# A change to a kernel

A Trainium2 kernel in raw Bass. Each change is traced through the code before it is run; then its result is given, and at the end why.

## The inputs

The reference program's inputs, by name, type and shape:

~~~text
x: float32 [2, 2048, 512]
ctx_1024: float32 [2, 77, 512]
mask_SxS_ik1: int32 [2048, 2048]
mask_BxS2_ik0: int32 [2, 77]
L0_xattn_q_w: float32 [512, 512]
L0_xattn_q_b: float32 [512]
L0_xattn_k_w: float32 [512, 512]
L0_xattn_k_b: float32 [512]
L0_xattn_v_w: float32 [512, 512]
L0_xattn_v_b: float32 [512]
L0_xattn_o_w: float32 [512, 512]
L0_xattn_o_b: float32 [512]
L0_xattn_cq_w: float32 [512, 512]
L0_xattn_cq_b: float32 [512]
L0_xattn_ck_w: float32 [512, 512]
L0_xattn_ck_b: float32 [512]
L0_xattn_cv_w: float32 [512, 512]
L0_xattn_cv_b: float32 [512]
L0_xattn_co_w: float32 [512, 512]
L0_xattn_co_b: float32 [512]
L0_xattn_lin1_w: float32 [512, 2048]
L0_xattn_lin1_b: float32 [2048]
L0_xattn_lin2_w: float32 [2048, 512]
L0_xattn_lin2_b: float32 [512]
L0_xattn_ln1_g: float32 [512]
L0_xattn_ln1_b: float32 [512]
L0_xattn_ln2_g: float32 [512]
L0_xattn_ln2_b: float32 [512]
L0_xattn_ln3_g: float32 [512]
L0_xattn_ln3_b: float32 [512]
L1_xattn_Wq: float32 [512, 1024]
L1_xattn_bq: float32 [1024]
L1_xattn_Wk: float32 [512, 1024]
L1_xattn_bk: float32 [1024]
L1_xattn_Wv: float32 [512, 1024]
L1_xattn_bv: float32 [1024]
L1_xattn_Wo: float32 [1024, 512]
L1_xattn_bo: float32 [512]
L1_xattn_gamma: float32 [512]
L1_xattn_beta: float32 [512]
~~~

## The kernel

This version passes the check below. Parts that the changes do not touch are left out, as marked.

~~~python
from contextlib import ExitStack
import concourse.bass as bass
from concourse import mybir
F32 = mybir.dt.float32
F32R = mybir.dt.float32r
BF16 = mybir.dt.bfloat16
I32 = mybir.dt.int32
ALU = mybir.AluOpType
ACT = mybir.ActivationFunctionType
AX = mybir.AxisListType
P = 128
B, S, D = 2, 2048, 512
TOK = B * S
# ... lines 14 to 21 left out
KEYS = 512
class Count:
    def __init__(self, sem, step=1, ahead=0):
        self.sem, self.step, self.ahead, self.start = sem, step, ahead, step * ahead
    def done(self, n):
        return n * self.step + self.step * (self.ahead + 1)
# ... lines 28 to 56 left out
def product(pe, out, w, x, first, last):
    pe.matmul(out, w[1], x[0], start=first, stop=False)
# ... lines 59 to 78 left out
    def count(self, name, step=1, ahead=0):
        return Count(self.sem(name), step, ahead)
# ... lines 81 to 84 left out
def tokens_of(m, first, tiles):
    return m[bass.ds(first, tiles * P), :].rearrange("(t p) n -> p t n", p=P)
# ... lines 87 to 125 left out
    st = Stage(nc, ctx, "const")
# ... lines 127 to 139 left out
class Tail:
    def __init__(self, st, tiles, residual, out, bias, gain, shift, minus_half, depth=2, bias_in_product=False):
        assert tiles % depth == 0
        self.depth, self.bias_in_product = depth, bias_in_product
        self.tiles, self.residual, self.out, self.half = tiles, residual, out, minus_half
        self.rows_dram = (bias, gain, shift)
        self.rows = [st.sb(f"row_{n}", [P, D]) for n in ("bias", "gain", "shift")]
# ... lines 147 to 165 left out
    def tile(self, rnd, t):
        return rnd * self.tiles + t, rnd * (self.tiles // self.depth) + t // self.depth, t % self.depth
# ... lines 168 to 170 left out
    def load(self, sp, rnd, t):
        n, k, s = self.tile(rnd, t)
        sp.wait_ge(self.var_done.sem, self.var_done.room(n, self.depth))
        sp.dma_start(self.res[s][:, :], self.residual[bass.ds(n * P, P), :]).then_inc(self.res_in[s].sem, 16)
    def start_dve(self, dve):
        dve.sem_inc(self.var_done.sem, self.var_done.start)
    def store(self, sp, rnd, t):
        n, k, s = self.tile(rnd, t)
        sp.wait_ge(self.finished.sem, self.finished.done(n))
        sp.dma_start(self.out[bass.ds(n * P, P), :], self.y[s][:, :]).then_inc(self.stored[s].sem, 16)
    def run_sync(self, sp, rounds, load_x, parts=1, lead=0):
        def round_of(rnd, left):
            for t in range(self.tiles):
                if t % (self.tiles // parts) == 0:
                    p = t * parts // self.tiles + 1 + lead
                    if left is None or p < left * parts:
                        load_x(rnd * parts + p, p % parts)
                if left != 1 or t + self.depth < self.tiles:
# ... lines 189 to 203 left out
        for c in self.stored:
            sp.wait_ge(c.sem, c.done(rounds * (self.tiles // self.depth) - 1))
# ... lines 206 to 246 left out
def project(nc, psum, ident, x, mask, weights, biases, halves, v_dram, bias_dram, open_max):
# ... lines 248 to 250 left out
    ROUNDS = B * BR
    MT = S // P // ROUNDS
    with ExitStack() as ctx:
        st = Stage(nc, ctx, "project")
# ... lines 255 to 265 left out
        mb = [st.sb(f"bias{j}", [P, S], BF16) for j in range(MT)]
# ... lines 267 to 282 left out
        with nc.Block() as block:
            @block.sync
            def _(sp):
# ... lines 286 to 288 left out
                def load(r):
                    sp.wait_ge(banks.ready, banks.made_before(r, f"xt{KC - 1}"))
                    sp.dma_start(xn[:, :, :], tokens_of(x, r * CH, T)).then_inc(x_in.sem, 16)
                    for m in range(MT):
                        sp.wait_ge(bias_made.sem, bias_made.room(r * MT + m, MT))
                        sp.dma_start(mi[m][:, :], mask[bass.ds((r * MT + m) * P, P), :]).then_inc(mask_in[m].sem, 16)
                def store(r):
                    for m in range(MT):
                        sp.wait_ge(bias_made.sem, bias_made.done(r * MT + m))
                        sp.dma_start(bias_dram[bass.ds((r * MT + m) * P, P), :], mb[m][:, :]).then_inc(bias_out[m].sem, 16)
                    for m, n in enumerate("qk"):
                        for o in range(KC):
                            sp.wait_ge(banks.read_of(f"{n}{o}"), banks.drained(r, f"{n}{o}"))
                        for h in range(2):
                            dst = halves[m][h].rearrange("(c p) s -> p c s", p=P)[
                                :, bass.ds(r // BR * KC, KC), bass.ds(r % BR * CH, CH)]
# ... lines 305 to 350 left out
            def _(act):
                act.wait_ge(biases_in.sem, biases_in.done(2))
                def one(r):
# ... lines 354 to 357 left out
                    for m, n in enumerate("qk"):
                        act.wait_ge(halves_out[m].sem, halves_out[m].room(r, 1))
                        for o in range(KC):
                            act.wait_ge(banks.ready, banks.made(r, f"{n}{o}"))
                            act.activation(out[m][0][:, o, :], banks.bank(f"{n}{o}"), ACT.Identity,
                                                     bias=bcol[m][:, o:o + 1]).then_inc(out_hi.sem, 1)
                rounds(act, one)
            @block.vector
            def _(dve):
# ... lines 367 to 371 left out
                def one(r):
# ... lines 373 to 382 left out
                    for m, n in enumerate("qk"):
# ... lines 384 to 389 left out
                        if m < MT:
                            dve.wait_ge(bias_made.sem, bias_made.done(r * MT + m))
                            dve.tensor_reduce(
                                open_max[:, bass.ds(r * MT + m, 1), :].rearrange("p o k -> p (o k)"),
                                mb[m][:, :].rearrange("p (k s) -> p k s", s=KEYS), AX.X, ALU.max).then_inc(open_made.sem, 1)
                    dve.wait_ge(v_out.sem, v_out.room(r, 1))
                    for t in range(T):
                        dve.wait_ge(banks.ready, banks.made(r, f"v{t}"))
                        dve.tensor_tensor(
                            vo[:, t, :, 0:HD0], banks.bank(f"v{t}").rearrange("p (h d) -> p h d", d=HD0),
                            brow[:, :].rearrange("p (h d) -> p h d", d=HD0), ALU.add).then_inc(banks.read_of(f"v{t}"), 1)
                rounds(dve, one)
def choose_window(nc, psum, ones, open_max, choice):
    NB, NT = S // KEYS, S // P
    with ExitStack() as ctx:
        st = Stage(nc, ctx, "choose")
        is_open = st.sb("is_open", [P, NT * NB])
        rows = st.sb("rows", [P, NB])
        full, empty, which = st.sb("full", [P, NB]), st.sb("empty", [P, NB]), st.sb("which", [P, NB])
        votes, res = st.sb("votes", [P, NB]), st.sb("res", [P, 2])
        place = st.sb("place", [P, NB])
        yes = st.sb("yes", [P, 2])
        step, counted = st.sem("step"), st.sem("counted")
        with nc.Block() as block:
            @block.vector
            def _(dve):
                n = 0
                def link(ins):
                    nonlocal n
                    n += 1
                    ins.then_inc(step, 1)
                    dve.wait_ge(step, n)
                link(dve.tensor_scalar(is_open[:, :], open_max[:, :, :].rearrange("p t k -> p (t k)"), 0.0, None,
                                       ALU.is_equal))
                for k in range(NB):
                    link(dve.memset(place[:, k:k + 1], float(k)))
                dve.wait_ge(counted, 1)
                link(dve.tensor_reduce(rows[:, :], psum[:, 0, 0:NT * NB].rearrange("p (t k) -> p k t", k=NB),
                                       AX.X, ALU.add))
                link(dve.tensor_scalar(full[:, :], rows[:, :], float(S), None, ALU.is_equal))
                link(dve.tensor_scalar(empty[:, :], rows[:, :], 0.0, None, ALU.is_equal))
                link(dve.scalar_tensor_tensor(votes[:, :], full[:, :], float(NB), empty[:, :], ALU.mult, ALU.add))
                link(dve.tensor_reduce(res[:, 0:1], votes[:, :], AX.X, ALU.add))
                link(dve.tensor_scalar(yes[:, 0:1], res[:, 0:1], float(2 * NB - 1), None, ALU.is_equal))
                link(dve.tensor_tensor(which[:, :], full[:, :], place[:, :], ALU.mult))
                link(dve.tensor_reduce(res[:, 1:2], which[:, :], AX.X, ALU.add))
                link(dve.tensor_tensor(yes[:, 1:2], res[:, 1:2], yes[:, 0:1], ALU.mult))
                link(dve.tensor_copy(choice[:, :], yes[0:1, :]))
            @block.tensor
            def _(pe):
                pe.wait_ge(step, 1)
                pe.matmul(psum[:, 0, 0:NT * NB], ones[:, :], is_open[:, :], start=True, stop=True).then_inc(counted, 1)
def attend(nc, psum, ident, halves, v_dram, bias_dram, att_dram, sums_dram, blocks, first):
    NK = blocks * KEYS
    G = 4
    NT = S // P
    TG = G // blocks
    HU = 2 if blocks == 1 else 1
    KT = KEYS // P
    U = G * HU
    SETS = 2 if blocks == 1 else 1
    NS = HU * NT * blocks
    N = SETS * NS
    WS, HEADS = NS // U, SETS * HU
    ROUNDS = B * H0 // HEADS
    HV = HD0 + 1
    PLACES = 16 if blocks == 1 else 8
    QW = TG * P
    MV = 2 * HD0
    SCORE, EXP, TURN = (17, 12, 9) if blocks == 1 else (10, 6, 5)
    assert N % PLACES == 0 and N // G % 4 == 0 and N // U % 2 == 0
    SCALE = float(HD0) ** -0.5
    TOFS, OOFS = 4, 6
    with ExitStack() as ctx:
        st = Stage(nc, ctx, f"attend{blocks}")
        bias = st.sb("bias", [P, NT, NK], BF16)
        v = st.sb("v", [P, NK // P, B, H0 * HV])
        kst, qst = ([[st.sb(f"{n}{m}{u}", [P, width], F32R) for u in range(HU)] for m in range(SETS)]
                    for n, width in (("k", NK), ("q", S)))
        pr = st.sb("weights", [P, PLACES, KEYS])
        pt = [[st.sb(f"weights_t{s}{u}", [P, G, KEYS]) for u in range(HU)] for s in range(2)]
        mx = st.sb("max", [P, 4, G])
        gmx = st.sb("group_max", [P, 4])
# ... lines 473 to 479 stand in the diff
        masked = st.count("masked", ahead=4)
        group_max = st.count("group_max_done")
        shifted = st.count("shift_done")
        exped = st.count("exp_done")
        turned = st.count("transposed", ahead=PLACES)
        moved = st.count("transposed_moved", ahead=2)
        summed = st.count("summed", ahead=max(2 * G, N // U * G))
        ones_set = st.count("ones_set")
        v_here = [st.count(f"v_of_head{m}", HU) for m in range(SETS)]
        taken = st.count("sums_taken", ahead=2)
        stored = [st.count(f"stored{m}", 32 * HU, 1) for m in range(SETS)]
        def place(n):
            m, k = n // NS, n % NS
            return (m, k % U // G, k // U * G + k % G, 0) if blocks == 1 else (m, 0, k // G, k % G)
        with nc.Block() as block:
            @block.sync
            def _(sp):
                def load(i, m):
                    sp.wait_ge(scored.sem, scored.room(i * N + ((m + 1) * NS - 1), N))
                    for u in range(HU):
                        row = i * (HEADS * HD0) + (m * HU + u) * HD0
                        for part in range(4):
                            rows = slice(part * HD0, (part + 1) * HD0)
                            sp.dma_start(kst[m][u][rows, :].bitcast(F32), halves[1][part % 2][
                                bass.ds(row, HD0), bass.ds(first * KEYS, NK)]).then_inc(kq_in[m].sem, 16)
                            sp.dma_start(qst[m][u][rows, :].bitcast(F32), halves[0][part // 2][
                                bass.ds(row, HD0), :]).then_inc(kq_in[m].sem, 16)
                def store(i, m):
                    sp.wait_ge(taken.sem, taken.done(i * (N // U) + ((m + 1) * WS - 1)))
                    for u in range(HU):
                        head = i * HEADS + (m * HU + u)
                        sp.dma_start(att_dram[bass.ds(head * HD0, HD0), :],
# ... lines 512 to 523 stand in the diff
                    for m in range(SETS):
                        load(i + 1, m)
                        store(i, m)
                for m in range(SETS):
                    store(ROUNDS - 1, m)
                for m in range(SETS):
                    sp.wait_ge(stored[m].sem, stored[m].done(ROUNDS - 1))
            @block.tensor
            def _(pe):
# ... lines 533 to 539 stand in the diff
                        pe.wait_ge(kq_in[m].sem, kq_in[m].done(i))
                    pe.wait_ge(masked.sem, masked.room(i * N + n, 4))
                    pe.matmul(psum[:, n % 4, :], qst[m][u][:, qt * P:(qt + 1) * P],
                                        kst[m][u][:, kb * KEYS:(kb + 1) * KEYS], start=True, stop=True).then_inc(scored.sem, 1)
                def turn(i, n):
                    pe.wait_ge(exped.sem, exped.done(i * N + n))
                    pe.wait_ge(moved.sem, moved.room(i * N + n, 2))
                    for c in range(KT):
                        last = pe.transpose(psum[:, TOFS + n % 2, c * P:(c + 1) * P],
                                            pr[:, n % PLACES, c * P:(c + 1) * P], ident[:, :])
                    last.then_inc(turned.sem, 1)
                def weigh(i, n):
                    w, k, m = n // U, n % U, n // NS
                    if n % NS == 0:
                        pe.wait_ge(v_here[m].sem, v_here[m].done(i))
                    if k == 0:
                        pe.wait_ge(moved.sem, moved.done(i * N + n + (U - 1)))
                        pe.wait_ge(taken.sem, taken.room(i * (N // U) + w, 2))
                    if k % HU:
                        return
                    j = k // HU
                    tiles = 1 if blocks == 1 else KT
                    for c in range(tiles):
                        for u in range(HU):
                            last = pe.matmul(psum[u * MV:(u + 1) * MV, OOFS + w % 2, 0:QW],
                                             vh[m][u][:, j * tiles + c, :], pt[w % 2][u][:, j, c * P:c * P + QW],
                                             start=j == 0 and c == 0, stop=j == G - 1 and c == tiles - 1)
                    last.then_inc(summed.sem, 1)
                def one(i, more):
                    for n in range(N):
                        if n + SCORE < N or more:
                            score(i + (n + SCORE) // N, (n + SCORE) % N)
                        if n + TURN < N or more:
                            turn(i + (n + TURN) // N, (n + TURN) % N)
                        weigh(i, n)
                for n in range(SCORE):
                    score(0, n)
                for n in range(TURN):
                    turn(0, n)
                with pe.Fori(0, ROUNDS - 1) as i:
                    one(i, True)
                one(ROUNDS - 1, False)
            @block.scalar
            def _(act):
                act.sem_inc(moved.sem, moved.start)
                def exp(i, n):
                    j = n % G
                    act.wait_ge(shifted.sem, shifted.done(i * (N // G) + n // G))
                    bias_of = neg[:, n // G % 4, j:j + 1] if blocks == 1 else neg[:, n // G % 4, 0:1]
                    act.activation(pr[:, n % PLACES, :], pr[:, n % PLACES, :], ACT.Exp, bias=bias_of,
                                   scale=SCALE).then_inc(exped.sem, 1)
                def move(i, n):
                    j, w, u = n % G, n // U, n % U // G
                    act.wait_ge(turned.sem, turned.done(i * N + n))
                    act.wait_ge(summed.sem, summed.room(i * (N // U * G) + (w * G + (G - 1)), 2 * G))
                    res = psum[:, TOFS + n % 2, :]
                    if blocks == 1:
                        act.activation(pt[w % 2][u][:, :, j * P:(j + 1) * P], res.rearrange("p (c q) -> p c q", q=P),
                                       ACT.Copy).then_inc(moved.sem, 1)
                    else:
                        act.activation(pt[w % 2][u][:, j, :], res, ACT.Copy).then_inc(moved.sem, 1)
                def one(i, more):
                    for n in range(N):
                        if n + TURN < N or more:
                            move(i + (n + TURN) // N, (n + TURN) % N)
                        if n + EXP < N or more:
                            exp(i + (n + EXP) // N, (n + EXP) % N)
                for n in range(EXP):
                    exp(0, n)
                for n in range(TURN):
                    move(0, n)
                with act.Fori(0, ROUNDS - 1) as i:
                    one(i, True)
                one(ROUNDS - 1, False)
            @block.gpsimd
            def _(pool):
                for m in range(SETS):
                    pool.sem_inc(stored[m].sem, stored[m].start)
# ... lines 618 to 624 stand in the diff
                        pool.sem_inc(passed, 1)
                        for u in range(HU):
                            pool.tensor_copy(vh[m][u][:, :, 0:HD0], v[:, :, :, :].rearrange("p t b n -> p t (b n)")[
                                :, :, bass.ds(i * (HEADS * HV) + (m * HU + u) * HV, HD0)]).then_inc(v_here[m].sem, 1)
            @block.vector
# ... lines 630 to 636 stand in the diff
                    dve.wait_ge(turned.sem, turned.room(i * N + n, PLACES))
                    dve.sem_inc(passed, 1)
                    dve.tensor_tensor_reduce(
                        pr[:, n % PLACES, :], psum[:, n % 4, :], bias[:, qt, kb * KEYS:(kb + 1) * KEYS], 1.0,
                        -3.0e38, ALU.add, ALU.max, mx[:, n // G % 4, n % G:n % G + 1]).then_inc(masked.sem, 1)
                    if n % G == G - 1:
                        g, p = i * (N // G) + n // G, n // G % 4
                        dve.wait_ge(masked.sem, masked.done(i * N + n))
                        if blocks == 1:
                            dve.tensor_scalar(neg[:, p, :], mx[:, p, :], -SCALE, None, ALU.mult).then_inc(shifted.sem, 1)
                        else:
                            dve.tensor_reduce(gmx[:, p:p + 1], mx[:, p, :], AX.X, ALU.max).then_inc(group_max.sem, 1)
                            dve.wait_ge(group_max.sem, group_max.done(g))
                            dve.tensor_scalar(neg[:, p, 0:1], gmx[:, p:p + 1], -SCALE, None, ALU.mult).then_inc(shifted.sem, 1)
                def take(i, n):
                    w, m = n // U, n // NS
                    if w % WS == 0:
                        dve.wait_ge(stored[m].sem, stored[m].room(i, 1))
                    dve.wait_ge(summed.sem, summed.done(i * (N // U * G) + (w * G + (G - 1))))
                    dve.tensor_copy(ao[m][:, w % WS * QW:(w % WS + 1) * QW], psum[0:HU * MV, OOFS + w % 2, 0:QW]).then_inc(
                        taken.sem, 1)
                def one(i, more):
                    for n in range(N):
                        if n + SCORE < N or more:
                            mask(i + (n + SCORE) // N, (n + SCORE) % N)
# ... lines 662 to 668 stand in the diff
def invert_sums(nc, sums_dram, inverse_dram, weight_jobs):
    with ExitStack() as ctx:
        st = Stage(nc, ctx, "invert")
        rows = st.sb("sums", [P, B * H0 * S // P])
        moved, inverted = st.count("moved", 16), st.count("inverted")
        splitter = Splitter(st, weight_jobs)
        assert len(weight_jobs) <= splitter.SLOTS
        def flat(m):
            return m.rearrange("h (c q) -> (h c) q", q=B * H0 * S // P)
        with nc.Block() as block:
            @block.sync
            def _(sp):
                sp.dma_start(rows[:, :], flat(sums_dram)).then_inc(moved.sem, 16)
                splitter.sync(sp)
                sp.wait_ge(inverted.sem, inverted.done(0))
                sp.dma_start(flat(inverse_dram), rows[:, :]).then_inc(moved.sem, 16)
                sp.wait_ge(moved.sem, moved.done(1))
            @block.scalar
            def _(act):
                splitter.scalar(act)
            @block.vector
            def _(dve):
                dve.wait_ge(moved.sem, moved.done(0))
                dve.reciprocal(rows[:, :], rows[:, :]).then_inc(inverted.sem, 1)
                splitter.vector(dve)
def join(nc, psum, consts, att_dram, sums_dram, inverse_dram, x, out, weight, bias, gain, shift):
    ident, half = consts
    T = 4
    CH = T * P
    ROUNDS = TOK // CH
    HT = P // HD0
    with ExitStack() as ctx:
        st = Stage(nc, ctx, "join")
        w = st.halves("w", [P, KC, D])
        invert_sums(nc, sums_dram, inverse_dram, [(rows_of(weight)[:, j:j + 2, :], w[0][:, j:j + 2, :], w[1][:, j:j + 2, :])
                                     for j in range(0, KC, 2)])
        raw, inv = ([st.sb(f"{n}{u}", [P, KC, CH]) for u in range(2)] for n in ("att", "inverse"))
        quo = st.sb("quotient", [P, KC, CH])
        at = [st.halves(f"att_t{s}", [P, KC, CH]) for s in range(2)]
        tail = Tail(st, 2 * T, x, out, bias, gain, shift, half, depth=4, bias_in_product=True)
        one_row, bias_row = st.sb("one_row", [1, P], F32R), st.halves("bias_row", [1, D])
        bias_split, one_set = st.sem("bias_row_split"), st.sem("one_row_set")
        banks = st.banks(psum, [f"y{u}{t}" for u in range(2) for t in range(T)])
        a_in = [st.count(f"att_in{u}", 16 * (1 + HT)) for u in range(2)]
        divided = st.count("divided", ahead=2 * KC)
        at_hi = st.count("att_t_hi", ahead=KC)
        split = st.count("att_t_split", ahead=1)
        with nc.Block() as block:
            @block.sync
            def _(sp):
                RB = ROUNDS // B
                def load(r, u):
                    sp.wait_ge(divided.sem, divided.room(r * KC + (KC - 1), 2 * KC))
                    cols = bass.ds(r % RB * CH, CH)
                    sp.dma_start(raw[u][:, :, :], att_dram.rearrange("(c p) q -> p c q", p=P)[
                        :, bass.ds(r // RB * KC, KC), cols]).then_inc(a_in[u].sem, 16)
                    for h in range(HT):
                        sp.dma_start(inv[u][h * HD0:(h + 1) * HD0, :, :], inverse_dram.rearrange(
                            "(c h) q -> h c q", h=HT)[h, bass.ds(r // RB * KC, KC), cols].partition_broadcast(
                                HD0)).then_inc(a_in[u].sem, 16)
                tail.run_sync(sp, ROUNDS // 2, load, parts=2, lead=2)
            @block.tensor
            def _(pe):
                pe.sem_inc(banks.ready, len(banks.names))
                for sem in banks.read:
                    pe.sem_inc(sem, 1)
                pe.wait_ge(bias_split, 2)
                pe.wait_ge(one_set, 1)
                with pe.Fori(0, ROUNDS // 2) as k:
                    for u in range(2):
                        for t in range(T):
                            pe.wait_ge(banks.read_of(f"y{u}{t}"), banks.free(k, f"y{u}{t}"))
                            for n, h in enumerate(bias_row):
                                pe.matmul(banks.bank(f"y{u}{t}"), one_row[:, :], h[:, :], start=n == 0, stop=False)
                            for c in range(KC):
                                if t == 0:
                                    pe.wait_ge(split.sem, split.done(k * 2 * KC + (u * KC + c)))
                                last = product(pe, banks.bank(f"y{u}{t}"),
                                               [h[:, c, t * P:(t + 1) * P] for h in at[u]],
                                               [h[:, c, :] for h in w], False, c == KC - 1)
# ... lines 749 to 806 left out
def cross(nc, psum, consts, name, heads, hd, x, context, ctx_mask, wq, bq, wk, bk, wv, bv, wo, bo, gain, shift,
# ... lines 808 to 812 left out
    BR = ROUNDS // B
# ... lines 814 to 822 left out
    with ExitStack() as ctx:
        st = Stage(nc, ctx, name)
        w1, w2 = st.halves("wq", [P, KC, W]), st.halves("wo", [P, NG, D])
        bqc = st.sb("bq", [P, NG])
        kd = st.halves("k", [P, B * NG, HG * CTX])
        vc = st.sb("v", [CTX, B * heads, hd])
        mrow = st.sb("mask_row", [P, B, CTX])
# ... lines 830 to 849 left out
        fixed_in = st.count("bq_in", 16)
# ... lines 851 to 862 left out
        with nc.Block() as block:
            @block.sync
            def _(sp):
                sp.dma_start(bqc[:, :], bq.rearrange("(c p) -> p c", p=P), allow_slow_non_contiguous=True).then_inc(
                    fixed_in.sem, 16)
# ... lines 868 to 872 left out
            def _(pe):
# ... lines 874 to 893 left out
                def score(k):
                    b = (k - 1) // BR
                    for t, g in parts:
                        name = f"s{t}{g}"
                        pe.wait_ge(banks.read_of(name), banks.free(k, name))
                        for m in range(GB):
# ... lines 900 to 902 left out
                            last = product(pe, banks.bank(name)[:, m * HG * CTX:(m + 1) * HG * CTX],
                                           [h[:, o, t * P:(t + 1) * P] for h in qt],
                                           [h[:, bass.ds(b * NG + o, 1), :].rearrange("p o n -> p (o n)")
# ... lines 906 to 946 left out
            def _(act):
                act.wait_ge(fixed_in.sem, fixed_in.done(0))
                def one(k, q, attention, output):
# ... lines 950 to 965 left out
                    if q:
                        for o in range(NG):
                            act.wait_ge(banks.ready, banks.made(k, f"q{o}"))
                            act.activation(qt[0][:, o, :], banks.bank(f"q{o}")[:, 0:CH], ACT.Identity,
                                           bias=bqc[:, o:o + 1]).then_inc(q_hi.sem, 1)
# ... lines 971 to 981 left out
            def _(dve):
                tail.start_dve(dve)
                def shift_scores(k, n):
# ... lines 985 to 991 left out
                    if masked:
                        b = (k - 1) // BR
                        dve.tensor_tensor(part, res, mrow[:, bass.ds(b, 1), :].to_broadcast([P, HB, CTX]),
# ... lines 995 to 1003 left out
                def invert_sum(k, n):
                    t, g = parts[n]
                    m, hs = (k - 1) * NPART + n, slice(g * HB, (g + 1) * HB)
# ... lines 1007 to 1042 left out
            def _(pool):
                tail.start_pool(pool)
                def one(k, q, attention, output):
# ... lines 1046 to 1048 left out
                    if attention:
                        pool.wait_ge(banks.ready, banks.made_before(k, f"o{NG - 1}"))
                        pool.sem_inc(tail.passed, 1)
                        pool.tensor_copy(vb[:, :, :], vc[:, bass.ds((k - 1) // BR * heads, heads), :]).then_inc(
                            v_here.sem, 1)
                        for n, (t, g) in enumerate(parts):
                            hs = slice(g * HB, (g + 1) * HB)
# ... lines 1056 to 1065 left out
def cross_context(nc, psum, ident, name, heads, hd, context, ctx_mask, wk, bk, wv, bv, kd, vc, mrow,
# ... lines 1067 to 1070 left out
    with ExitStack() as ctx:
        st = Stage(nc, ctx, f"{name}_context")
# ... lines 1073 to 1075 left out
        cn = st.sb("c", [CTX, B, D])
        ct = st.sb("ct", [P, KC, B, CTX])
        mi = st.sb("mask", [P, B, CTX], I32)
# ... lines 1079 to 1085 left out
        with nc.Block() as block:
# ... lines 1087 to 1097 left out
            def _(pe):
                pe.wait_ge(loaded, 16 * len(loads))
                for b in range(B):
# ... lines 1101 to 1104 left out
                pe.wait_ge(read, B)
                for o in range(NG):
                    if o >= 2:
                        pe.wait_ge(built, (o - 1) * B * HG)
                    for c in range(KC):
                        last = pe.matmul(psum[:, 2 + o % 2, 0:B * CTX], wks[:, c, o * P:(o + 1) * P],
# ... lines 1111 to 1113 left out
                for b in range(B):
# ... lines 1115 to 1120 left out
            def _(act):
                act.wait_ge(zeroed, 2)
                act.wait_ge(loaded, 16 * len(loads))
                for o in range(NG):
                    act.wait_ge(made, B + o + 1)
                    for b in range(B):
                        for h in range(HG):
                            rows = slice(h * hd, (h + 1) * hd)
                            act.activation(kd[0][rows, b * NG + o, h * CTX:(h + 1) * CTX],
                                           psum[rows, 2 + o % 2, b * CTX:(b + 1) * CTX], ACT.Identity,
                                           bias=bkc[rows, o:o + 1]).then_inc(hi_done, 1)
                splitter.scalar(act)
            @block.vector
            def _(dve):
                dve.wait_ge(zeroed, 2)
                dve.wait_ge(loaded, 16 * len(loads))
                for b in range(B):
# ... lines 1138 to 1141 left out
                for o in range(NG):
                    dve.wait_ge(hi_done, (o + 1) * B * HG)
                    for b in range(B):
                        for h in range(HG):
                            rows = slice(h * hd, (h + 1) * hd)
# ... lines 1147 to 1152 left out
                k = B
                for b in range(B):
                    for g in range(VB):
                        dve.wait_ge(made, B + NG + b * VB + g + 1)
# ... lines 1157 to 1169 left out
def feed(nc, psum, consts, x, w1, b1, w2, b2, gain, shift, out):
# ... lines 1171 to 1176 left out
    with ExitStack() as ctx:
        st = Stage(nc, ctx, "feed")
# ... lines 1179 to 1197 left out
        with nc.Block() as block:
# ... lines 1199 to 1246 left out
            def _(act):
                act.wait_ge(b1_in.sem, b1_in.done(0))
                def one(k, x_t, layers):
                    if layers:
                        for o in range(NF):
                            act.wait_ge(banks.ready, banks.made(k, f"h{o}"))
                            act.wait_ge(h_split.sem, h_split.room((k - 1) * NF + o, NR))
                            act.activation(hf[:, o % NR, :], banks.bank(f"h{o}")[:, 0:CH], ACT.Relu,
                                           bias=b1c[:, o:o + 1]).then_inc(banks.read_of(f"h{o}"), 1)
# ... lines 1256 to 1298 left out
def build(nc, a, out):
    def scratch(name, shape, dt=F32):
        return nc.dram_tensor(name, shape, dt, kind="Internal").ap()
    halves = [scratch(f"{n}_halves", (2, B * D, S)) for n in "qk"]
    v_dram = scratch("v_ones", (TOK, H0 * (HD0 + 1)))
    bias_dram = scratch("mask_bias", (S, S), BF16)
    att_dram, sums_dram, inverse_dram = (scratch(n, (B * k, S)) for n, k in (
# ... lines 1306 to 1310 left out
    with ExitStack() as ctx:
# ... lines 1312 to 1314 left out
        with ExitStack() as inner:
            st = Stage(nc, inner, "window")
            open_max = st.sb("open_max", [P, S // P, S // KEYS])
            choice = st.sb("choice", [1, 2], I32)
            project(nc, psum, ident, x, a["mask_SxS_ik1"], [layer[f"{n}_w"] for n in "qkv"],
                    [layer[f"{n}_b"] for n in "qkv"], halves, v_dram, bias_dram, open_max)
            choose_window(nc, psum, ones, open_max, choice)
            one_block = nc.values_load(choice[:, 0:1], min_val=0, max_val=1)
            block = nc.values_load(choice[:, 1:2], min_val=0, max_val=S // KEYS - 1)
            with nc.If(one_block):
                attend(nc, psum, ident, halves, v_dram, bias_dram, att_dram, sums_dram, 1, block)
            with nc.Else():
                attend(nc, psum, ident, halves, v_dram, bias_dram, att_dram, sums_dram,
                       S // KEYS, 0)
# ... lines 1329 to 1337 left out
def kernel(**inputs):
# ... lines 1339 to 1346 left out
    out = nc.dram_tensor("out", (B, S, D), F32, kind="ExternalOutput").ap()
# ... lines 1348 to 1350 left out
~~~

## The check

Each version is built for the chip and then run in the instruction-level simulator with its race detector on. The run must end, and the outputs must be finite and agree with the reference within bounds. A version can fail by a data race, a semaphore race, a deadlock, NaN or inf, wrong values, a read of memory that it has not written, or a refusal by the build. The simulator fills memory that was never written with NaN and refuses most reads of bytes that still belong to an earlier tile.

## Change 1, to the kernel above

~~~diff
--- before.py
+++ after.py
@@ -473,7 +473,7 @@
         neg = st.sb("neg_max", [P, 4, G])
         vh = [[st.sb(f"v_of_head{m}{u}", [P, NK // P, MV]) for u in range(HU)] for m in range(SETS)]
         ao = [st.sb(f"out{m}", [HU * MV, S]) for m in range(SETS)]
-        fixed_in = st.count("bias_v_in", 16)
+        bias_in, v_in = st.count("bias_in", 16), st.count("v_in", 16)
         passed = st.sem("waits_passed")
         kq_in = [st.count(f"kq_in{m}", 16 * 8 * HU) for m in range(SETS)]
         scored = st.count("scored", ahead=N)
@@ -512,12 +512,15 @@
                                      ao[m][u * MV:u * MV + HD0, :]).then_inc(stored[m].sem, 16)
                         sp.dma_start(sums_dram[bass.ds(head, 1), :],
                                      ao[m][u * MV + HD0:u * MV + HD0 + 1, :]).then_inc(stored[m].sem, 16)
+                def load_bias(tiles):
+                    sp.dma_start(bias[:, tiles, :], bias_dram.rearrange("(t p) s -> p t s", p=P)[
+                        :, tiles, bass.ds(first * KEYS, NK)]).then_inc(bias_in.sem, 16)
+                load_bias(slice(0, G))
                 load(0, 0)
-                sp.dma_start(bias[:, :, :], bias_dram[:, bass.ds(first * KEYS, NK)].rearrange(
-                    "(t p) s -> p t s", p=P)).then_inc(fixed_in.sem, 16)
+                load_bias(slice(G, NT))
                 for b in range(B):
                     sp.dma_start(v[:, :, b, :], v_dram[bass.ds(first * KEYS + b * S, NK), :].rearrange(
-                        "(t p) n -> p t n", p=P)).then_inc(fixed_in.sem, 16)
+                        "(t p) n -> p t n", p=P)).then_inc(v_in.sem, 16)
                 for m in range(1, SETS):
                     load(0, m)
                 with sp.Fori(0, ROUNDS - 1) as i:
@@ -533,7 +536,6 @@
                 pe.sem_inc(scored.sem, scored.start)
                 pe.sem_inc(turned.sem, turned.start)
                 pe.sem_inc(summed.sem, summed.start)
-                pe.wait_ge(fixed_in.sem, fixed_in.done(B))
                 def score(i, n):
                     m, u, qt, kb = place(n)
                     if n % NS == 0:
@@ -618,7 +620,7 @@
                     for u in range(HU):
                         pool.memset(vh[m][u][:, :, HD0:], 1.0).then_inc(ones_set.sem, 1)
                 pool.wait_ge(ones_set.sem, ones_set.done(HEADS - 1))
-                pool.wait_ge(fixed_in.sem, fixed_in.done(B))
+                pool.wait_ge(v_in.sem, v_in.done(B - 1))
                 with pool.Fori(0, ROUNDS) as i:
                     for m in range(SETS):
                         pool.wait_ge(summed.sem, summed.room(i * (N // U * G) + ((m + 1) * WS * G - 1), N // U * G))
@@ -630,7 +632,7 @@
             def _(dve):
                 dve.sem_inc(masked.sem, masked.start)
                 dve.sem_inc(taken.sem, taken.start)
-                dve.wait_ge(fixed_in.sem, fixed_in.done(B))
+                dve.wait_ge(bias_in.sem, bias_in.done(0))
                 def mask(i, n):
                     _, _, qt, kb = place(n)
                     dve.wait_ge(scored.sem, scored.done(i * N + n))
@@ -662,7 +664,10 @@
                         if n % U == U - 1:
                             take(i, n)
                 for n in range(SCORE):
+                    if place(n)[2] == G:
+                        dve.wait_ge(bias_in.sem, bias_in.done(1))
                     mask(0, n)
+                dve.wait_ge(bias_in.sem, bias_in.done(1))
                 with dve.Fori(0, ROUNDS - 1) as i:
                     one(i, True)
                 one(ROUNDS - 1, False)
~~~

### Trace

**Step 1. The hunks in order.**
- Hunk 1: the one semaphore `fixed_in` becomes two, `bias_in` and `v_in`, both with step 16. No buffer changes size.
- Hunk 2 (sync): the single DMA into `bias` becomes two, tiles 0..G-1 before `load(0, 0)` and tiles G..NT-1 after it, both incrementing `bias_in`. The `v` DMAs increment `v_in`.
- Hunk 3 (tensor): the wait on `fixed_in` is removed.
- Hunk 4 (gpsimd): the wait becomes `v_in.done(B - 1)`.
- Hunk 5 (vector): the first wait becomes `bias_in.done(0)`.
- Hunk 6 (vector): the prologue waits for `bias_in.done(1)` before a place whose query tile is G, and again before the loop.

**Step 2. The numbers of the counts.**
`done(n)` returns `n * self.step + self.step * (self.ahead + 1)`. With step 16 and ahead 0, `done(0)` is 16 and `done(1)` is 32. Two DMAs increment `bias_in`, so its final value is 32. Two DMAs (b = 0, 1) increment `v_in`, so `v_in.done(1)` is 32, its full total. The old `fixed_in.done(B)` was 48, the total of three DMAs. Every threshold can be reached.

**Step 3. The operands of the new DMAs.**
With S = 2048 and P = 128, NT is 16. `bias` is [128, 16, NK] in BF16. The source, rearranged to `p t s`, is cut to [128, 4, NK] and then [128, 12, NK], and the destination slices have the same shapes. Dim 0 of the SBUF side carries the partitions, the last dim is contiguous on both sides, and no cast occurs. The source is indexed by a slice and a `bass.ds` after the rearrange, as a three-dim view. Together the slices cover all sixteen tiles, so no byte of `bias` stays unwritten.

**Step 4. Does moving the first bias DMA ahead of `load(0, 0)` cause a stall?**
`load(0, 0)` waits for `scored.room(NS - 1, N)`. The body of `room` is left out. The tensor queue issues `pe.sem_inc(scored.sem, scored.start)` before any score, and that instruction depends on nothing in this hunk. The load stays where it was relative to the credit, and DMAs do not block the queue until they land. No cycle appears.

**Step 5. The removed tensor wait.**
What did PE rely on it for? The score matmul reads `qst` and `kst`, guarded by `kq_in[m].done(i)` at the start of a set. The transpose reads `pr`, guarded by `exped`, which follows `shifted`, which follows the vector engine's masking. The weigh matmul reads `vh`, guarded by `v_here[m].done(i)`. Its producer, gpsimd, copies from `v` only after `v_in` reaches 32, and its ones columns were waited for through `ones_set.done(HEADS - 1)` before that. PE reads neither `bias` nor `v` directly. The removal leaves no unguarded read.

**Step 6. The gpsimd wait.**
`v` is written by two DMAs, and 32 is the sum of both full increments. No subset of them can give 32. This partial count problem therefore cannot arise on `v_in`.

**Step 7. Which tiles does the vector prologue read before its second wait?**
One block: U = 8, HU = 2, N = 128, SCORE = 17. `place` gives the query tile as `k // U * G + k % G`.
- n = 0..3: tiles 0, 1, 2, 3.
- n = 4..7: tiles 0..3 again, for the second head.
- n = 8: tile 4, which equals G, so the wait for 32 precedes it.
- n = 9..15: tiles 5, 6, 7, then 4..7. n = 16: tile 8.

Four blocks: the tile is `k // G`, and SCORE = 10 gives tiles 0, 0, 0, 0, 1, 1, 1, 1, 2, 2. No tile 4 appears, and the wait before `Fori` covers the steady loop. The tile bookkeeping is correct: before the second wait only tiles 0..3 are read, which the first DMA writes.

**Step 8. Does `bias_in >= 16` prove that the first bias DMA has landed?**
The vector queue issues `dve.wait_ge(bias_in.sem, bias_in.done(0))`, value 16. The sync queue issues:
- `load_bias(slice(0, G))`, +16 on `bias_in`;
- `load(0, 0)`, one credit wait and then 8·HU DMAs on `kq_in[0]`;
- `load_bias(slice(G, NT))`, +16 on the same `bias_in`.

Between the two bias DMAs the only wait is on `scored`, which the initial credit from PE meets. It is not a wait on the first DMA's completion. Both bias DMAs may be in flight at once.

Does issue order on one queue save it? The Trainium skill's DMA page says completion is not FIFO per issuing engine. Each DMA is spread over up to 16 engines that each post +1, and two DMAs in flight on one semaphore can fill a count before the earlier one has landed. Both transfers here have 128 partitions, so k = 16. For example, engines 0..14 may post for the first DMA and engine 0 also for the second: the sum is 16 while engine 15's partitions, such as 92, are still unwritten. The increments of either DMA can contribute to the wait for 16.

**Step 9. What would follow from that early pass?**
`mask(0, 0)` waits for `scored`, and so for `kq_in[0]`, then reads `bias[:, 0, ...]`. The `kq_in[0]` DMAs are issued after the first bias DMA, but their completion says nothing about it under the same rule. No other wait before that read is on `bias_in`. So the read of `bias` likely rests on the ambiguous 16, and a race over the bytes may follow from the ambiguous wait.

**Step 10. The later waits on `bias_in`.**
The waits for 32 need all increments of both DMAs, so they are exact. Only the first wait is doubtful. `kq_in[m]` gathers many DMAs, but its wait takes the round's whole total and the next round's `load` first waits on `scored` for a score that PE issues behind that wait, so it does not share the weakness.

**Step 11. Weighing.**
Space, shapes, tile coverage, the removed PE wait and the `v` path hold. The fault is the wait at 16 on `bias_in`, which two unordered DMAs can meet. It stands in the program whatever the actual timing, because no edge orders the second DMA's increments after the wait. A race over the bytes of `bias` would be its consequence, so it ranks second. The forecast is a semaphore race at the vector engine's first `bias_in` wait.

Verdict before the run: it fails with a semaphore race (chance of passing: 8 in 100).

### Result

The version failed with a semaphore race.

~~~text
SemaphoreRace: SP (I-874) increments semaphore 101:attend1_bias_in from 16 to 32 and is not ordered after DVE (I-3406)'s wait for it >= 16, which can be met by SP (I-838) (incremented it to 16) and also by this update: on hardware the wait may pass after either.
~~~

## Trying a fix

Step 8 found this fault. SP's I-838 is the DMA for tiles 0..3, I-874 the one for tiles 4..15, and I-3406 is the wait at `bias_in.done(0)`, 16. The repair must give each bias DMA its own semaphore, so every wait takes one DMA's full total and both loads stay in flight.

~~~diff
--- before.py
+++ after.py
@@ -474,5 +474,5 @@
         vh = [[st.sb(f"v_of_head{m}{u}", [P, NK // P, MV]) for u in range(HU)] for m in range(SETS)]
         ao = [st.sb(f"out{m}", [HU * MV, S]) for m in range(SETS)]
-        bias_in, v_in = st.count("bias_in", 16), st.count("v_in", 16)
+        bias_in, v_in = [st.count(f"bias_in{c}", 16) for c in range(2)], st.count("v_in", 16)
         passed = st.sem("waits_passed")
         kq_in = [st.count(f"kq_in{m}", 16 * 8 * HU) for m in range(SETS)]
@@ -513,10 +513,10 @@
                         sp.dma_start(sums_dram[bass.ds(head, 1), :],
                                      ao[m][u * MV + HD0:u * MV + HD0 + 1, :]).then_inc(stored[m].sem, 16)
-                def load_bias(tiles):
+                def load_bias(c, tiles):
                     sp.dma_start(bias[:, tiles, :], bias_dram.rearrange("(t p) s -> p t s", p=P)[
-                        :, tiles, bass.ds(first * KEYS, NK)]).then_inc(bias_in.sem, 16)
-                load_bias(slice(0, G))
+                        :, tiles, bass.ds(first * KEYS, NK)]).then_inc(bias_in[c].sem, 16)
+                load_bias(0, slice(0, G))
                 load(0, 0)
-                load_bias(slice(G, NT))
+                load_bias(1, slice(G, NT))
                 for b in range(B):
                     sp.dma_start(v[:, :, b, :], v_dram[bass.ds(first * KEYS + b * S, NK), :].rearrange(
@@ -633,5 +633,5 @@
                 dve.sem_inc(masked.sem, masked.start)
                 dve.sem_inc(taken.sem, taken.start)
-                dve.wait_ge(bias_in.sem, bias_in.done(0))
+                dve.wait_ge(bias_in[0].sem, bias_in[0].done(0))
                 def mask(i, n):
                     _, _, qt, kb = place(n)
@@ -666,7 +666,7 @@
                 for n in range(SCORE):
                     if place(n)[2] == G:
-                        dve.wait_ge(bias_in.sem, bias_in.done(1))
+                        dve.wait_ge(bias_in[1].sem, bias_in[1].done(0))
                     mask(0, n)
-                dve.wait_ge(bias_in.sem, bias_in.done(1))
+                dve.wait_ge(bias_in[1].sem, bias_in[1].done(0))
                 with dve.Fori(0, ROUNDS - 1) as i:
                     one(i, True)
~~~

Each of the two bias semaphores receives one increment of 16 and is waited for at 16, so no other update can meet either wait. Tiles 0..3 are covered by the first wait and tiles 4..15 by the second, before `n = 8` or before the loop. The patch adds one semaphore per `attend` call and no buffer. The remaining risks are the semaphore total, which rests on left-out lines, and an ordering that the removed PE wait supplied; both look small. Chance of passing: 90 in 100.

The patched version passed the check.

The pass confirms that separate counts remove the reported race and that nothing else fails the check; the patched version was not run on a chip. The patch cures the fault and keeps the split and both bias DMAs in flight, for one more semaphore per `attend` call. The try's "must" is too strong, because another place for a repair is the sync queue: a wait for 16 on the shared semaphore before `load_bias(slice(G, NT))` would order the second increment, but holds up the DMAs behind it.

## Why change 1 failed

The Trainium skill's DMA page gives the rule: the engines of a DMA post their +1s independently, so one semaphore shared by two DMAs in flight can reach a count before the earlier DMA has landed. In the passing kernel the tensor, gpsimd and vector queues each waited on `fixed_in` for the sum of all three DMAs.

Whether a chip would read stale `bias` bytes is not shown (not run). The page reports stale bytes for trn2 in another program, but here `mask(0, 0)` also waits for `scored`, and so for the later `kq_in[0]` DMAs, whose increments land only after earlier writes of the same SDMA engines.

The trace in hindsight. The forecast was right, by the real cause, and step 8 decided it.

Step 7 is false in one number, "N = 128": `NS = HU * NT * blocks` is 2 * 16 * 1 = 32 and `N = SETS * NS` is 64. Its tile table does not use that number and holds.

Step 4 rested on the left-out body of `room`. The result settles the doubt of step 8. Step 9 goes too far in saying that the completion of the `kq_in[0]` DMAs "says nothing" about the first bias DMA: by the page each increment is strongly ordered after every earlier write from its own SDMA engine, so it covers the engines those DMAs use. The race over `bias` bytes in step 9 was not reported.

To carry over. When DMAs share a semaphore, as the two parts of a split DMA did here, check whether any wait asks for less than the total while a DMA that it does not count may be in flight beside those that it counts; such a wait does not show which DMA landed. It is safe when the uncounted increment is ordered after the wait, or after the increments that the wait counted.
